# A change to a kernel

A Trainium2 kernel in raw Bass. Each change is traced through the code before it is run; then its result is given, and at the end why.

## The inputs

From the reference program:

~~~python
kernel_name = 'mk_perceiver_d1_seqx_r4_9c2898'
~~~

The reference program's inputs, by name, type and shape:

~~~text
x: float32 [16, 64, 1024]
ctx_4096: float32 [16, 1024, 1024]
L0_xattn_x1_scale: float32 [1]
L0_xattn_x1_zp: float32 [1]
L0_xattn_x2_scale: float32 [1]
L0_xattn_x2_zp: float32 [1]
L0_attn_Wqkv: float32 [1024, 1088]
L0_attn_Wo: float32 [1024, 1024]
L0_ffn_weight: float32 [1024, 1024]
L0_ffn_bias: float32 [1024]
L0_ffn_gate_w: float32 [8, 1024]
L0_ffn_in_channel_scale: float32 [8, 1024]
L0_ffn_out_channel_scale: float32 [8, 1024]
~~~

## The kernel

This version passes the check below. Parts that the changes do not touch are left out, as marked.

~~~python
from contextlib import ExitStack
import numpy as np
import concourse.bass as bass
from concourse import mybir
F32 = mybir.dt.float32
F16 = mybir.dt.float16
BF16 = mybir.dt.bfloat16
U8 = mybir.dt.uint8
FP8 = mybir.dt.float8e4
I16 = mybir.dt.int16
I32 = mybir.dt.int32
ALU = mybir.AluOpType
ACT = mybir.ActivationFunctionType
AX = mybir.AxisListType
P = 128
B, S, H = 16, 64, 1024
TILES = B * S // P
NH, D = 32, 32
NQKV = NH * D + 2 * D
KT = H // P
E = 8
HALF = 512
# ... lines 23 to 31 left out
UNITS = 66
def alibi_table():
# ... lines 34 to 38 left out
    t = np.where(d[None, :, None, :] <= 0, t, np.float32(NEG_INF))
    return np.ascontiguousarray(t.reshape(P, NH // 2 * S).astype(np.float32))
def wo_rows(wo):
    halves = wo.reshape(2, 2, 2, 2, 2, D, H).transpose(3, 0, 2, 1, 4, 5, 6)
    return halves.reshape(NH * D, H)
class Step:
# ... lines 45 to 54 stand in the diff
    @staticmethod
    def stages(i):
        return {"N": i + 1 < TILES, "F": 0 <= i < TILES, "M": 1 <= i <= TILES}
    def __init__(self, i):
        self.i = i
        has = self.stages(i)
        self.next, self.front, self.middle = has["N"], has["F"], has["M"]
        self.back = i >= 2
        self.names = [n for r, n in self.order(i) if has[r]]
        self.used = sum(self.stages(k)[r] for k in range(-1, i) for r, _ in self.order(k))
    def is_step(self, *steps):
        return self.i in steps
    def bank(self, name):
        return (self.used + self.names.index(name)) % 2
    def turn(self, name):
        return (self.used + self.names.index(name)) // 2
    def last_bank(self, back):
        return (self.used + 1 + back) % 2
    def turns_before(self, bank):
        return (self.used + 1 - bank) // 2
class Chain:
    def __init__(self, e, sem):
        self.e, self.sem, self.n = e, sem, 0
    def link(self, ins):
        ins.then_inc(self.sem, 1)
        self.n += 1
        self.e.wait_ge(self.sem, self.n)
def run_steps(first_half, second_half):
    second_half(Step(-1))
    for i in range(TILES + 2):
        first_half(Step(i))
        second_half(Step(i))
# ... lines 87 to 94 stand in the diff
            return ctx.enter_context(nc.sbuf_tensor(name, shape, dt))
        def sem(name):
            return ctx.enter_context(nc.semaphore(name))
        Wqkv = [sb(f"Wqkv_{p}", [P, KT, NQKV], F16) for p in ("hi", "lo")]
        Wo_hl = sb("Wo", [P, 2, KT, H], F16)
        Wo = [Wo_hl[:, p] for p in range(2)]
        sgn = sb("sgn", [P, KT, H], FP8)
        under_wo = Wo_hl[:, :, :, :].rearrange("p a k n -> p (a k n)").bitcast(F32)
        under_sgn = sgn[:, :, :].rearrange("p k n -> p (k n)").bitcast(F32)
# ... lines 104 to 116 stand in the diff
        quant = sb("quant", [P, 4], F32)
        (qS1, qZ1, qS2, qZ2) = (quant[:, k:k + 1] for k in range(4))
# ... lines 119 to 121 left out
        ring = sb("ring", [P, RING, 2 * H], F32)
# ... lines 123 to 126 left out
        X = [sb(f"X{k}", [P, H], F32) for k in range(2)]
        XN = sb("XN", [P, H], F32)
        X2 = sb("X2", [P, H], F32)
# ... lines 130 to 134 left out
        ln2T = sb("ln2T", [P, KT, P], F32)
# ... lines 136 to 140 left out
        Pr = sb("Pr", [P, 2, NH // 2 * S], F32)
        PT = [sb(f"PT_{p}", [P, 2, HALF], F16) for p in ("hi", "lo")]
        tok = sb("tok", [P, H], F32)
        st = [sb(f"st{k}", [P, 2, 6], F32) for k in range(3)]
        small = sb("small", [P, 21], F32)
        mv = [small[:, 2 * k:2 * k + 2] for k in range(3)]
        rstd = [small[:, 6 + 2 * k:8 + 2 * k] for k in range(3)]
        rowsum = small[:, 15:17]
# ... lines 149 to 153 left out
        rT = sb("rT", [4 * E, P], F16)
        C = ctx.enter_context(nc.psum_tensor("C", [P, 2, HALF], F32))
        T = ctx.enter_context(nc.psum_tensor("T", [P, 2, HALF], F32))
        R = ctx.enter_context(nc.psum_tensor("R", [P, 4, HALF], F32))
        s_quant = sem("s_quant")
        s_const = sem("s_const")
        s_alibi = sem("s_alibi")
        s_bias = sem("s_bias")
        s_warm = sem("s_warm")
        s_ld = [sem(f"s_ld{k}") for k in range(RING)]
# ... lines 164 to 173 stand in the diff
        s_ctx = sem("s_ctx")
        s_st = [sem(f"s_st{k}") for k in range(3)]
        s_rstd = [sem(f"s_rstd{k}") for k in range(3)]
        s_a = sem("s_a")
        s_row = sem("s_row")
        s_xc = sem("s_xc")
# ... lines 180 to 202 left out
        s_Ta = sem("s_Ta")
# ... lines 204 to 226 left out
        x_v = x.rearrange("b s h -> (b s) h").rearrange("(t p) h -> t p h", p=P)
# ... lines 228 to 238 left out
        def subtract_max(e, t, h, b):
            rows = Pr[:, b, h * HALF:(h + 1) * HALF].rearrange("p (g k) -> p g k", k=S)
            e.wait_ge(s_mx, t * 4 + 2 * h + b + 1)
            e.tensor_tensor(rows, rows, mx[:, b, 8 * h:8 * h + 8].unsqueeze(2).broadcast_to([P, 8, S]),
# ... lines 243 to 250 stand in the diff
            def load_piece(slot, use, dst, src):
                at_least(e, s_rf[slot], use)
                e.dma_start(dst, src).then_inc(s_ld[slot], 16)
            def load_context(t, first, count):
                for c in range(first, first + count):
                    pair, b = divmod(c, 2)
# ... lines 257 to 275 stand in the diff
                if s.is_step(0):
                    for k in range(KT):
                        e.dma_start(wqkv_raw[k], wqkv_v[:, k, :]).then_inc(s_lw[k], 16)
                if s.is_step(1):
                    for k in range(KT // 2):
                        load_piece(k, weight_uses("wo"), weight_piece(k), wo_v[:, 2 * k:2 * k + 2, :])
                    for k in range(KT // 2):
                        load_piece(k, weight_uses("ffn"), weight_piece(k), wt_v[:, 2 * k:2 * k + 2, :])
                    e.dma_start(bias_sb[:, :], bias.rearrange("(o n) -> o n", o=1)
# ... lines 285 to 291 stand in the diff
            chain = Chain(e, s_pool)
            link = chain.link
            e.memset(rs[:, 3:4], 0.0).then_inc(s_warm, 1)
            e.memset(bfill[:, BRING * H // 2:], BASE_PAIR).then_inc(s_fill, 1)
            for m in (ident, ident_h):
                link(e.memset(m[:, :], 0.0))
# ... lines 298 to 301 left out
            for h in range(2):
                link(e.memset(vbd[0][h * S:(h + 1) * S, :, 2 * D + h:2 * D + h + 1], 1.0))
            for k, value in enumerate((-0.5, EPS)):
                link(e.memset(consts[:, k:k + 1], value))
            e.nop().then_inc(s_init, 1)
            def inv_std(k, t):
                e.wait_ge(s_st[k], t + 1)
# ... lines 309 to 322 stand in the diff
                    subtract_max(e, s.i - 1, 1, 1)
                if s.is_step(1):
                    inv_std(1, s.i)
                for n in range(2):
                    if s.back:
# ... lines 328 to 330 left out
                            e.wait_ge(s_x2b, s.i - 1)
                        e.tensor_tensor(X2[:, cols], X2[:, cols], XL[:, cols], ALU.add).then_inc(s_y, 1)
# ... lines 333 to 339 stand in the diff
                if s.middle:
                    if s.is_step(1):
# ... lines 342 to 365 stand in the diff
                before = (t - 1) * 4 + 4 if c < 2 else (t - 1) * 4 + c // 2 + 1
                at_least(e, s_ctx, before if c < BRING else t * 4 + 1)
                e.activation(b8[:, c % BRING, :], ring[:, slot, :], ACT.Identity, scale=qR2,
                             bias=qZ2).then_inc(s_rf[slot], 1)
            def wqkv_hi(first, count):
                for k in range(first, first + count):
                    e.wait_ge(s_lw[k], 16)
                    e.activation(Wqkv[0][:, k, :], wqkv_raw[k], ACT.Identity, scale=C_W).then_inc(s_whi, 1)
            def wo_hi(k):
                e.wait_ge(s_ld[k], (weight_uses("wo") + 1) * 16)
                if k == 0:
                    e.wait_ge(s_wlo, KT)
                e.activation(Wo[0][:, 2 * k:2 * k + 2, :], weight_piece(k), ACT.Identity, scale=C_W)\
                    .then_inc(s_whi, 1)
            def sign(k):
                e.wait_ge(s_ld[k], (weight_uses("ffn") + 1) * 16)
                e.activation(sgn[:, 2 * k:2 * k + 2, :], weight_piece(k), ACT.Sign, scale=1.0,
                             saturate=False).then_inc(s_rf[k], 1)
            def exp(s, h, b):
                m = s.i - 1
                cols = slice(h * HALF, (h + 1) * HALF)
                e.wait_ge(s_sub[b], m * 2 + h + 1)
                e.activation(Pr[:, b, cols], Pr[:, b, cols], ACT.Exp).then_inc(s_exp, 1)
# ... lines 389 to 399 left out
            def pt_hi(s, h, b):
                n = (s.i - 1) * 4 + 2 * h + b
                e.wait_ge(s_PT, n + 1)
                at_least(e, s_pv, n - 1)
                hi_part(PT[0][:, b, :], T[:, s.bank(f"PT{h}{b}"), :], 1.0, s_pthi)
            def ta_hi(s, h):
                m = s.i - 1
                e.wait_ge(s_Ta, m * 2 + h + 1)
# ... lines 408 to 417 left out
            def kv_copy(s):
# ... lines 419 to 423 left out
                at_least(e, s_pv, s.i * 4)
                for b in range(2):
                    for h in range(2):
                        last = e.activation(vbd[0][h * S:(h + 1) * S, b, h * D:(h + 1) * D],
                                            C[b * S:(b + 1) * S, 0, D:2 * D], ACT.Identity, scale=dq)
                last.then_inc(s_vhi, 1)
# ... lines 430 to 437 stand in the diff
                e.wait_ge(s_qT, s.i * 2 + c + 1)
                if c == 0:
                    at_least(e, s_sc, s.i * 2)
                hi_part(qT[0][:, :, 4 * c:4 * c + 4, :].rearrange("p b g t -> p b (g t)"),
                        R[:, 2 + c, :].rearrange("p (b q) -> p b q", b=2), dq, s_qhi)
# ... lines 443 to 449 stand in the diff
                                        T[:, s.bank("Tk"), 0:P].rearrange("p (b k) -> p b k", b=2),
                                        ACT.Identity, scale=pair_sb[:, j:j + 1])
                last.then_inc(s_khi, 1)
            def t0_copy(s):
                bank = s.bank("T0")
                e.wait_ge(s_T0, s.i + 2)
                at_least(e, s_ctx, s.i * 4 + 4)
                e.activation(aT[:, :, :].rearrange("p k t -> p (k t)"), T[:, bank, :].bitcast(F16),
                             ACT.Identity).then_inc(s_free[bank], 1)
            def router_exp(s):
                m = s.i - 1
                e.wait_ge(s_nmx, m + 1)
                e.activation(rt[:, E:2 * E], rt[:, 0:E], ACT.Exp, bias=rs[:, 0:1]).then_inc(s_rexp, 1)
            def rt_copy(s):
# ... lines 464 to 466 left out
                hi_part(rT[:, :], T[0:4 * E, s.bank("rT"), :].bitcast(F16)[:, 0:P], 1.0,
                        s_free[s.bank("rT")])
            def xs_hi(s, c):
# ... lines 470 to 472 left out
                    e.wait_ge(s_qT, s.i * 2 + 2)
# ... lines 474 to 493 stand in the diff
                    conv(s.i, 6)
                if b:
                    outscale_copy(s)
                if m:
                    exp(s, 0, 0)
                    exp(s, 0, 1)
                    pt_hi(s, 0, 0)
                    pt_hi(s, 0, 1)
                if s.is_step(2):
# ... lines 503 to 560 stand in the diff
                if s.is_step(-1):
                    return entry()
                if s.is_step(0):
                    return second_half_0(s)
                if s.is_step(1):
# ... lines 566 to 572 stand in the diff
                    pt_hi(s, 1, 0)
                    pt_hi(s, 1, 1)
                if f:
                    conv(s.i, 7)
# ... lines 577 to 616 left out
        def _(e):
            chain = Chain(e, s_dve)
            link = chain.link
            def lo_part(dst, src, hi, scale, done):
                if scale == 1.0:
                    e.tensor_tensor(dst, src, hi, ALU.subtract).then_inc(done, 1)
                else:
                    e.scalar_tensor_tensor(dst, src, scale, hi, ALU.mult, ALU.subtract)\
                        .then_inc(done, 1)
            e.memset(bfill[:, 0:BRING * H // 2], BASE_PAIR).then_inc(s_fill, 1)
            e.wait_ge(s_quant, 4 * 16)
            link(e.reciprocal(qR2, qS2))
            link(e.tensor_scalar(qZ2s, qZ2, BASE, None, ALU.add))
            e.tensor_tensor(qS12, qS1, qS2, ALU.mult).then_inc(s_prep, 1)
            e.wait_ge(s_prep, 1)
            link(e.reciprocal(qR1, qS1))
            link(e.tensor_scalar(zi32[:, :], qZ1, 0.0, 255.0, ALU.max, ALU.min))
            link(e.tensor_copy(qZi, zi32[:, :]))
            link(e.tensor_tensor(qF, qZi, qZ1, ALU.subtract))
            link(e.tensor_scalar(zflag[:, :], qF, 0.0, None, ALU.not_equal))
# ... lines 637 to 642 left out
            e.tensor_copy(zfrac[:, 2, :], qT2.broadcast_to([P, S])).then_inc(s_prep, 1)
            e.wait_ge(s_prep, 2)
            def wqkv_lo(first, count):
                for k in range(first, first + count):
                    e.wait_ge(s_whi, k + 1)
                    lo_part(Wqkv[1][:, k, :], wqkv_raw[k], Wqkv[0][:, k, :], C_W, s_wlo)
            def wo_lo(first, count):
                for k in range(first, first + count):
# ... lines 651 to 660 stand in the diff
                for h in halves:
                    half_stats(k, src, h)
                e.sem_inc(s_step, 1)
                e.bn_aggr(mv[k][:, :], st[k][:, :, :].rearrange("p a s -> p (a s)")).then_inc(s_st[k], 1)
            def norm(k, t, src, ins_done):
                e.wait_ge(s_rstd[k], t + 1)
# ... lines 667 to 691 stand in the diff
                e.wait_ge(s_xc, s.i + 1)
                e.scalar_tensor_tensor(src[:, :], C[:, :, :].rearrange("p a n -> p (a n)"), qS12,
                                       src[:, :], ALU.mult, ALU.add).then_inc(s_x1, 1)
                e.wait_ge(s_x1, s.i + 1)
                stats(1, src)
            def norm1(s):
                if s.back:
                    e.wait_ge(s_y, (s.i - 1) * 2)
                norm(1, s.i, X[s.i % 2], lambda ins: ins.then_inc(s_xl1, 1))
            def t1_lo(s, c):
                bank = s.bank(f"T1{c}")
                e.wait_ge(s_t1hi, s.i * 2 + c + 1)
                sl = slice(4 * c, 4 * c + 4)
                lo_part(T16[1][:, sl, :].rearrange("p k t -> p (k t)"), T[:, bank, :],
                        T16[0][:, sl, :].rearrange("p k t -> p (k t)"), C_LN, s_free[bank])
# ... lines 707 to 729 left out
            def scores_in(t, h, b):
                e.wait_ge(s_sc, t * 2 + b + 1)
                if t == 0:
                    e.wait_ge(s_alibi, 16)
                at_least(e, s_PT, t * 4)
                cols = slice(h * HALF, (h + 1) * HALF)
                e.scalar_tensor_tensor(Pr[:, b, cols], R[:, 2 * b + h, :], SCALE, alibi_sb[:, cols],
                                       ALU.mult, ALU.add).then_inc(s_stt, 1)
            def row_max(t, h, b):
                e.wait_ge(s_stt, t * 4 + 2 * h + b + 1)
                e.tensor_reduce(mx[:, b, 8 * h:8 * h + 8], Pr[:, b, h * HALF:(h + 1) * HALF]
                                .rearrange("p (g k) -> p g k", k=S), AX.X, ALU.max).then_inc(s_mx, 1)
            def pt_lo(s, h, b):
                bank = s.bank(f"PT{h}{b}")
                e.wait_ge(s_pthi, (s.i - 1) * 4 + 2 * h + b + 1)
                lo_part(PT[1][:, b, :], T[:, bank, :], PT[0][:, b, :], 1.0, s_free[bank])
            def attn_rows(s, h, b):
                n = (s.i - 1) * 4 + 2 * h + b
                e.wait_ge(s_pv, n + 1)
                at_least(e, s_an, n)
                u = R[:, 2 * b + h, 0:4 * UNITS].rearrange("p (u w) -> p u w", w=UNITS)
                link(e.reciprocal(rcp[:, :, :], u[:, :, 2 * D:UNITS]))
                o = tok[:, (2 * b + h) * 256:(2 * b + h + 1) * 256]
                e.tensor_tensor(o.rearrange("p (u h d) -> p u h d", u=4, h=2),
                                u[:, :, 0:2 * D].rearrange("p u (h d) -> p u h d", h=2),
                                rcp[:, :, :].unsqueeze(3).broadcast_to([P, 4, 2, D]),
                                ALU.mult).then_inc(s_an, 1)
            def ta_lo(s, h):
                bank = s.bank(f"Ta{h}")
                e.wait_ge(s_tahi, (s.i - 1) * 2 + h + 1)
                for b in range(2):
                    last = e.scalar_tensor_tensor(
                        attT_half(1, h)[:, b, :, :],
                        T[:, bank, b * 256:(b + 1) * 256].rearrange("p (g t) -> p g t", t=S),
                        C_ATT, attT_half(0, h)[:, b, :, :], ALU.mult, ALU.subtract)
                last.then_inc(s_free[bank], 1)
            def x2(s, n):
                m = s.i - 1
# ... lines 768 to 775 stand in the diff
                e.wait_ge(s_x2, m * 2 + n + 1)
                if n == 0:
                    half_stats(2, X2, 0)
                else:
                    stats(2, X2, (1,))
            def norm2(s):
# ... lines 782 to 786 left out
                norm(2, m, X2, lambda ins: ins.then_inc(s_xl2, 1))
            def router_max(s):
                m, bank = s.i - 1, s.bank("rl")
                e.wait_ge(s_rl, m + 1)
                e.tensor_copy(rt[:, 0:E], T[:, bank, 0:E]).then_inc(s_free[bank], 1)
                e.wait_ge(s_free[bank], s.turn("rl") + 1)
                e.tensor_reduce(rs[:, 0:1], rt[:, 0:E], AX.X, ALU.max, negate=True).then_inc(s_nmx, 1)
# ... lines 794 to 804 left out
            def xs(s, c):
                m, bank, sl = s.i - 1, s.bank(f"is{c}"), slice(4 * c, 4 * c + 4)
                e.wait_ge(s_is, m * 2 + c + 1)
                rows = ln2T[:, sl, :].rearrange("p k t -> p (k t)")
# ... lines 809 to 814 left out
            def result(s, n):
# ... lines 816 to 819 left out
                e.scalar_tensor_tensor(XL[:, cols], R[:, 2 + n, :], 1.0 / C_XS, XL[:, cols],
# ... lines 821 to 826 stand in the diff
                    scores_in(s.i - 1, 1, 1)
# ... lines 828 to 842 stand in the diff
                    pt_lo(s, 1, 0)
# ... lines 844 to 889 stand in the diff
                scores_in(s.i, 0, 0)
                scores_in(s.i, 0, 1)
                router_max(s)
                router_probs(s)
                row_max(s.i, 0, 0)
                subtract_max(e, s.i, 0, 0)
# ... lines 896 to 898 left out
                xs_lo(s, 1)
# ... lines 900 to 906 stand in the diff
                    return second_half_1(s)
                if f:
                    x1(s)
                if m:
                    ta_lo(s, 1)
# ... lines 912 to 918 stand in the diff
                    t1_lo(s, 0)
                    t1_lo(s, 1)
# ... lines 921 to 924 left out
                def second_norm():
# ... lines 926 to 932 stand in the diff
                    q_lo(s, 0)
# ... lines 934 to 957 left out
        def _(e):
            e.wait_ge(s_init, 1)
            e.wait_ge(s_prep, 2)
            uneven = e.alloc_register("uneven")
            e.reg_load(uneven, zflag[0:1, 0:1])
            low, high = range(KT // 2), range(KT // 2, KT)
# ... lines 964 to 975 left out
            def t0(s):
                bank = bank_for(s, "T0")
                e.wait_ge(s_a, s.i + 2)
                rows = a16[:, :].rearrange("p (c k) -> p k c", k=KT)
                for k in range(KT):
                    last = e.transpose(T[:, bank, :].bitcast(F16)[:, k * P:(k + 1) * P],
                                       rows[:, k, :], ident_h[:, :])
                last.then_inc(s_T0, 1)
            def context(t, pair, s=None):
# ... lines 985 to 997 left out
                def rows(k):
# ... lines 999 to 1004 left out
                products(1, rows(1), False, pair == 3).then_inc(s_ctx, 1)
# ... lines 1006 to 1010 left out
            def t1(s):
                e.wait_ge(s_xl1, s.i + 1)
                for c in range(2):
                    transposes(s, f"T1{c}", [XL[:, k * P:(k + 1) * P] for k in range(4 * c, 4 * c + 4)],
                               s_T1)
# ... lines 1016 to 1027 left out
            def query(s, n, ks=range(KT)):
                if n == 0 and k_low(ks):
                    at_least(e, s_an, s.i * 4)
                for k in ks:
                    rows = [t[:, k, :].rearrange("p (b t) -> p b t", b=2) for t in T16]
                    for g in range(4):
                        dst = R[:, 2 + n, :].rearrange("p (b g t) -> p g b t", b=2, t=S)[:, g]
# ... lines 1035 to 1046 left out
            def scores(s, b):
# ... lines 1048 to 1051 left out
                for pair in range(4):
                    for x, y in ((0, 0), (0, 1), (1, 0)):
                        for r in range(2):
                            rows = slice(64 * r, 64 * r + 64)
# ... lines 1056 to 1067 left out
            def pv(s, h, b):
# ... lines 1069 to 1078 left out
                for n in range(4):
                    dst = R[:, 2 * b + h, n * UNITS:(n + 1) * UNITS]
# ... lines 1081 to 1087 left out
            def project(s, n, ks):
# ... lines 1089 to 1094 left out
                for k in ks:
                    if s.is_step(1) and n == 0:
                        e.wait_ge(s_rf[k // 2], weight_uses("wo") + 1)
# ... lines 1098 to 1116 left out
            def router_t(s):
                bank = bank_for(s, "rT")
                e.wait_ge(s_rst, s.i)
                e.transpose(T[0:4 * E, bank, :].bitcast(F16)[:, 0:P],
                            rstack[:, :, :].rearrange("p a e -> p (a e)"), ident_h[:, :])\
                    .then_inc(s_rT, 1)
            def inscale(s, c):
                bank = bank_for(s, f"is{c}")
# ... lines 1125 to 1131 stand in the diff
                                    start=True, stop=True)
# ... lines 1133 to 1144 left out
            def ffn(s, n, ks):
                for k in ks:
                    for part in range(2):
                        last = e.matmul(R[:, 2 + n, :], T16[part][:, k, :],
                                        sgn[:, k, n * HALF:(n + 1) * HALF],
# ... lines 1150 to 1169 stand in the diff
                    context(s.i, 2)
                if b:
                    outscale(s, 0)
                    ffn(s, 0, low)
# ... lines 1174 to 1198 left out
            def entry(s):
                t0(s)
                context(s.i + 1, 0, s)
                context(s.i + 1, 1)
            def second_half_0(s):
                t1(s)
                for k in range(KT):
# ... lines 1206 to 1215 stand in the diff
                kv(s)
                ta(s, 0)
                query(s, 0)
# ... lines 1219 to 1225 stand in the diff
                project(s, 1, high)
                scores(s, 0)
# ... lines 1228 to 1238 stand in the diff
                    return entry(s)
                if s.is_step(0):
                    return second_half_0(s)
                if s.is_step(1):
# ... lines 1243 to 1270 left out
                if n:
                    context(s.i + 1, 1)
                if m:
                    inscale(s, 1)
                if f:
# ... lines 1276 to 1296 stand in the diff
            for n, a in arrays.items()]
    out = nc.dram_tensor("out", (B, S, H), F32, kind="ExternalOutput").ap()
    build(nc, *args, out)
    r = run_bass_kernel_spmd(nc, [arrays], core_ids=[0])
    return r.results[0]["out"]
~~~

## The check

Each version is built for the chip and then run in the instruction-level simulator with its race detector on. The run must end, and the outputs must be finite and agree with the reference within bounds. A version can fail by a data race, a semaphore race, a deadlock, NaN or inf, wrong values, a read of memory that it has not written, or a refusal by the build. The simulator fills memory that was never written with NaN and refuses most reads of bytes that still belong to an earlier tile.

## Change 1, to the kernel above

~~~diff
--- before.py
+++ after.py
@@ -45,10 +45,10 @@
     T_ORDER = [("M", "PT00"), ("M", "PT01"), ("M", "PT10"), ("M", "PT11"), ("M", "Ta0"), ("M", "Ta1"),
                ("F", "T10"), ("F", "T11"), ("M", "T20"), ("M", "T21"), ("F", "Tk"), ("M", "rl"),
                ("N", "T0"), ("M", "rT"), ("M", "is0"), ("M", "is1")]
+    T_ORDER_0 = [("N", "T0"), ("F", "T10"), ("F", "T11"), ("F", "Tk")]
     T_ORDER_1 = [("M", "PT00"), ("M", "PT01"), ("M", "PT10"), ("M", "PT11"), ("F", "T10"), ("F", "T11"),
-                 ("M", "Ta0"), ("M", "Ta1"), ("F", "Tk"), ("N", "T0"), ("M", "T20"), ("M", "T21"),
-                 ("M", "rl"), ("M", "rT"), ("M", "is0"), ("M", "is1")]
-    T_ORDER_0 = [("F", "T10"), ("F", "T11"), ("N", "T0"), ("F", "Tk")]
+                 ("M", "Ta0"), ("M", "Ta1"), ("F", "Tk"), ("M", "T20"), ("M", "T21"),
+                 ("M", "rl"), ("N", "T0"), ("M", "rT"), ("M", "is0"), ("M", "is1")]
     @classmethod
     def order(cls, i):
         return {0: cls.T_ORDER_0, 1: cls.T_ORDER_1}.get(i, cls.T_ORDER)
@@ -87,8 +87,7 @@
 def at_least(e, sem, value):
     if value > 0:
         e.wait_ge(sem, value)
-def build(nc, x, context, s1_in, z1_in, s2_in, z2_in, wqkv, wo, w_t, bias, gate_t, in_scale,
-          out_scale, alibi, part_mask, pair_mask, out):
+def build(nc, x, context, wqkv, wo, w_t, bias, quant_in, small_in, scales_in, alibi, out):
     ctx = ExitStack()
     with ctx:
         def sb(name, shape, dt):
@@ -104,13 +103,13 @@
         wqkv_raw = [under_wo[:, k * NQKV:(k + 1) * NQKV] for k in range(KT - 1)] + [under_sgn[:, 0:NQKV]]
         alibi_sb = sb("alibi_sb", [P, NH // 2 * S], F32)
         bias_sb = sb("bias_sb", [P, H], F32)
-        gate_sb = sb("gate_sb", [P, KT, E], F32)
-        insc = sb("insc", [4 * E, H], F16)
-        outsc = sb("outsc", [4 * E, H], F16)
+        small_sb = sb("small_sb", [P, 4 + KT * E], F32)
+        gate_sb = small_sb[:, 4:].rearrange("p (k e) -> p k e", e=E)
+        mask_sb, pair_sb = small_sb[0:4 * E, 0:2], small_sb[:, 2:4]
+        scales = sb("scales", [4 * E, 2, H], F16)
+        insc, outsc = scales[:, 0, :], scales[:, 1, :]
         ident = sb("ident", [P, P], F32)
         ident_h = sb("ident_h", [P, P], F16)
-        mask_sb = sb("mask_sb", [4 * E, 2], F32)
-        pair_sb = sb("pair_sb", [P, 2], F32)
         zfrac = sb("zfrac", [P, 3, S], BF16)
         zflag = sb("zflag", [P, 1], I32)
         consts = sb("consts", [P, 2], F32)
@@ -164,10 +163,10 @@
         s_rf = [sem(f"s_rf{k}") for k in range(RING)]
         s_lw = [sem(f"s_lw{k}") for k in range(KT)]
         s_x = sem("s_x")
+        s_xa = sem("s_xa")
         s_out = sem("s_out")
         s_init = sem("s_init")
         s_prep = sem("s_prep")
-        s_prepa = sem("s_prepa")
         s_whi = sem("s_whi")
         s_wlo = sem("s_wlo")
         s_fill = sem("s_fill")
@@ -243,8 +242,7 @@
                             ALU.subtract).then_inc(s_sub[b], 1)
         def attT_half(part, h):
             return attT[part][:, 4 * h:4 * h + 4, :].rearrange("p g (b t) -> p b g t", b=2)
-        in_raw = X2[0:4 * E, :]
-        out_raw = ln2T[0:4 * E, :, :].rearrange("p k t -> p (k t)")
+        scales_raw = Pr[0:4 * E, :, :]
         block = ctx.enter_context(nc.Block())
         @block.sync
         def _(e):
@@ -257,19 +255,15 @@
                     src = ctx_v[t * 2 + b:t * 2 + b + 1, :, pair * 2 * H:(pair + 1) * 2 * H]
                     load_piece(c % RING, uses(t, c), ring[:, c % RING, :],
                                src.rearrange("o p n -> (o p) n"))
-            def load_constants():
-                for dst, src in ((mask_sb[:, :], part_mask), (pair_sb[:, :], pair_mask),
-                                 (gate_sb[:, :, :], gate_t.rearrange("(k p) e -> p k e", p=P))):
-                    e.dma_start(dst, src).then_inc(s_const, 16)
-                for dst, src in ((in_raw, in_scale), (out_raw, out_scale)):
-                    for k in range(4):
-                        e.dma_start(dst[k * E:(k + 1) * E, :], src).then_inc(s_const, 16)
+            e.dma_start(quant[:, :], quant_in).then_inc(s_quant, 16)
             def first_half(s):
                 if not s.front:
                     return
                 load_context(s.i, 0, 4)
                 if s.is_step(0):
-                    load_constants()
+                    e.dma_start(X[1][:, :], x_v[1]).then_inc(s_xa, 16)
+                    e.dma_start(small_sb[:, :], small_in).then_inc(s_const, 16)
+                    e.dma_start(scales_raw, scales_in).then_inc(s_const, 16)
                 if s.is_step(1):
                     e.dma_start(alibi_sb[:, :], alibi).then_inc(s_alibi, 16)
                 load_context(s.i, 4, 4)
@@ -285,7 +279,6 @@
                                 .broadcast_to([P, H])).then_inc(s_bias, 16)
             run_steps(first_half, lambda s: None)
             e.wait_ge(s_out, 16 * TILES)
-        SMALL_CONST = 16 * (3 + 8)
         dq = 1.0 / (C_W * C_LN)
         @block.gpsimd
         def _(e):
@@ -309,14 +302,10 @@
                 link(e.tensor_tensor(rstd[k][:, 0:1], mv[k][:, 1:2], consts[:, 1:2], ALU.add))
                 e.tensor_tensor(rstd[k][:, 1:2], rstd[k][:, 0:1], consts[:, 0:1], ALU.pow)\
                     .then_inc(s_rstd[k], 1)
-            def prepare_scales(k):
-                raw, sc = ((in_raw, insc), (out_raw, outsc))[k]
-                e.wait_ge(s_prepa, k + 1)
-                high, low = (mask_sb[:, n:n + 1].broadcast_to([4 * E, H]) for n in range(2))
-                link(e.tensor_tensor(raw, raw, sc[:, :], ALU.subtract))
-                link(e.tensor_tensor(raw, raw, low, ALU.mult))
-                link(e.tensor_tensor(sc[:, :], sc[:, :], high, ALU.mult))
-                e.tensor_tensor(sc[:, :], sc[:, :], raw, ALU.add).then_inc(s_prep, 1)
+            def with_row_sum(t, src):
+                e.wait_ge(s_row, t + 1)
+                e.tensor_tensor(X[t % 2][:, :], src[:, :], rowsum[:, 1:2].broadcast_to([P, H]), ALU.add)\
+                    .then_inc(s_xc, 1)
             def first_half(s):
                 if s.middle:
                     subtract_max(e, s.i - 1, 0, 1)
@@ -333,7 +322,9 @@
             def second_half(s):
                 if s.front and not s.is_step(1):
                     inv_std(1, s.i)
-                if s.next:
+                if s.is_step(-1):
+                    inv_std(0, 0)
+                elif s.next and not s.is_step(0):
                     inv_std(0, s.i + 1)
                 if s.middle:
                     inv_std(2, s.i - 1)
@@ -342,24 +333,21 @@
                         e.wait_ge(s_bias, 16)
                     e.wait_ge(s_xl2, s.i)
                     e.tensor_tensor(X2[:, :], X2[:, :], bias_sb[:, :], ALU.add).then_inc(s_x2b, 1)
-                if s.next:
-                    e.wait_ge(s_row, s.i + 2)
+                if s.is_step(-1):
+                    with_row_sum(0, X[0])
+                    inv_std(0, 1)
+                    with_row_sum(1, X[1])
+                elif s.next and not s.is_step(0):
                     at_least(e, s_x2, s.i * 2)
-                    e.tensor_tensor(X[(s.i + 1) % 2][:, :], XN[:, :],
-                                    rowsum[:, 1:2].broadcast_to([P, H]), ALU.add)\
-                        .then_inc(s_xc, 1)
-                if s.is_step(-1):
-                    prepare_scales(0)
-                    prepare_scales(1)
+                    with_row_sum(s.i + 1, XN)
             run_steps(first_half, second_half)
         @block.scalar
         def _(e):
             def hi_part(dst, src, scale, done):
                 e.activation(dst, src, ACT.Identity, scale=scale).then_inc(done, 1)
-            def load_x(s):
-                at_least(e, s_xc, s.i + 1)
-                e.dma_start(XN[:, :], x_v[s.i + 1:s.i + 2].rearrange("o p h -> (o p) h"))\
-                    .then_inc(s_x, 16)
+            def load_x(t):
+                e.wait_ge(s_xc, t)
+                e.dma_start(XN[:, :], x_v[t]).then_inc(s_x, 16)
             def conv(t, c):
                 slot, use = c % RING, uses(t, c)
                 e.wait_ge(s_ld[slot], (use + 1) * 16)
@@ -430,8 +418,6 @@
             def t2_copy(s, c):
                 m = s.i - 1
                 e.wait_ge(s_T2, m * 2 + c + 1)
-                if s.is_step(1) and c == 0:
-                    e.wait_ge(s_prep, 4)
                 hi_part(ln2T[:, 4 * c:4 * c + 4, :].rearrange("p k t -> p (k t)"),
                         T[:, s.bank(f"T2{c}"), :], 1.0, s_free[s.bank(f"T2{c}")])
             def q_hi(s, c):
@@ -443,7 +429,7 @@
             def k_hi(s):
                 e.wait_ge(s_Tk, s.i + 1)
                 if s.is_step(0):
-                    e.wait_ge(s_const, SMALL_CONST)
+                    e.wait_ge(s_const, 32)
                 at_least(e, s_sc, s.i * 2)
                 for j in range(2):
                     last = e.activation(kbd[0][:, :, j * S:(j + 1) * S],
@@ -474,20 +460,23 @@
                 if c == 0 and not s.front:
                     e.wait_ge(s_ffn, m * 2)
                 hi_part(T16[0][:, 4 * c:4 * c + 4, :], ln2T[:, 4 * c:4 * c + 4, :], 1.0, s_xshi)
-            for n, scalar in enumerate((s1_in, z1_in, s2_in, z2_in)):
-                e.dma_start(quant[:, n:n + 1], scalar.rearrange("(o c) -> o c", o=1).broadcast_to([P, 1]))\
-                    .then_inc(s_quant, 16)
-            load_x(Step(-1))
+            e.dma_start(X[0][:, :], x_v[0]).then_inc(s_xa, 16)
             e.wait_ge(s_warm, 1)
             e.wait_ge(s_fill, 2)
             e.activation(rs[:, 2:3], rs[:, 3:4], ACT.Identity)
             e.wait_ge(s_prep, 1)
+            def first_half_1(s):
+                conv(s.i, 6)
+                exp(s, 0, 0)
+                exp(s, 0, 1)
+                pt_hi(s, 0, 0)
+                pt_hi(s, 0, 1)
+                conv(s.i, 7)
             def first_half(s):
                 f, m, b = s.front, s.middle, s.back
                 if s.is_step(1):
-                    conv(s.i, 6)
-                    conv(s.i, 7)
-                elif s.is_step(2):
+                    return first_half_1(s)
+                if s.is_step(2):
                     conv(s.i, 4)
                     conv(s.i, 5)
                 elif f:
@@ -503,58 +492,60 @@
                     conv(s.i, 6)
             def entry():
                 s = Step(-1)
-                conv(s.i + 1, 0)
-                conv(s.i + 1, 1)
-                conv(s.i + 1, 2)
+                conv(0, 0)
+                conv(0, 1)
+                conv(0, 2)
                 t0_copy(s)
-                conv(s.i + 1, 3)
-                conv(s.i + 1, 4)
-                conv(s.i + 1, 5)
+                conv(0, 3)
+                conv(0, 4)
+                conv(0, 5)
             def second_half_0(s):
-                load_x(s)
-                conv(s.i, 7)
-                wqkv_hi(0, 3)
+                conv(0, 7)
+                wqkv_hi(0, 2)
+                t0_copy(s)
+                wqkv_hi(2, 2)
                 t1_hi(s, 0)
                 t1_hi(s, 1)
-                wqkv_hi(3, 5)
+                wqkv_hi(4, 4)
                 for c in range(4):
-                    conv(s.i + 1, c)
+                    conv(1, c)
                 kv_copy(s)
                 q_hi(s, 0)
                 q_hi(s, 1)
                 k_hi(s)
-                t0_copy(s)
-                conv(s.i + 1, 4)
-                conv(s.i + 1, 5)
+                conv(1, 4)
+                conv(1, 5)
             def second_half_1(s):
-                load_x(s)
+                load_x(2)
                 exp(s, 1, 0)
                 exp(s, 1, 1)
                 pt_hi(s, 1, 0)
                 pt_hi(s, 1, 1)
+                wo_hi(0)
                 t1_hi(s, 0)
                 t1_hi(s, 1)
-                wo_hi(0)
+                wo_hi(1)
                 kv_copy(s)
                 ta_hi(s, 0)
+                wo_hi(2)
                 ta_hi(s, 1)
-                wo_hi(1)
-                wo_hi(2)
+                wo_hi(3)
                 q_hi(s, 0)
                 k_hi(s)
-                wo_hi(3)
+                sign(0)
+                sign(1)
                 q_hi(s, 1)
-                for k in range(4):
-                    sign(k)
-                t0_copy(s)
+                sign(2)
+                sign(3)
+                conv(2, 0)
                 t2_copy(s, 0)
                 t2_copy(s, 1)
-                conv(s.i + 1, 0)
+                conv(2, 1)
                 router_exp(s)
-                conv(s.i + 1, 1)
+                t0_copy(s)
                 rt_copy(s)
-                conv(s.i + 1, 2)
-                conv(s.i + 1, 3)
+                conv(2, 2)
+                conv(2, 3)
                 xs_hi(s, 0)
                 xs_hi(s, 1)
             def second_half(s):
@@ -566,7 +557,7 @@
                     return second_half_1(s)
                 f, m, b, n = s.front, s.middle, s.back, s.next
                 if n:
-                    load_x(s)
+                    load_x(s.i + 1)
                 if m:
                     exp(s, 1, 0)
                     exp(s, 1, 1)
@@ -651,10 +642,14 @@
                     e.wait_ge(s_whi, KT + k + 1)
                     hi, lo = (w[:, 2 * k:2 * k + 2, :] for w in Wo)
                     lo_part(lo, weight_piece(k), hi, C_W, s_rf[k])
-            def prepare_scales():
-                e.wait_ge(s_const, SMALL_CONST)
-                e.tensor_copy(insc[:, :], in_raw).then_inc(s_prepa, 1)
-                e.tensor_copy(outsc[:, :], out_raw).then_inc(s_prepa, 1)
+            def scales_hi():
+                e.wait_ge(s_const, 32)
+                link(e.tensor_copy(scales[:, :, :], scales_raw))
+                link(e.tensor_tensor(scales_raw, scales_raw, scales[:, :, :], ALU.subtract))
+            def scales_by_part():
+                link(e.tensor_scalar(scales_raw, scales_raw, mask_sb[:, 1:2], None, ALU.mult))
+                e.scalar_tensor_tensor(scales[:, :, :], scales[:, :, :], mask_sb[:, 0:1], scales_raw,
+                                       ALU.mult, ALU.add).then_inc(s_prep, 1)
             def half_stats(k, src, h):
                 link(e.bn_stats(st[k][:, h, :], src[:, h * HALF:(h + 1) * HALF]))
             def stats(k, src, halves=(0, 1)):
@@ -667,25 +662,30 @@
                 ins = e.tensor_scalar(XL[:, :], src[:, :], mv[k][:, 0:1], rstd[k][:, 1:2],
                                       ALU.subtract, ALU.mult)
                 ins_done(ins)
-            def norm0(s, between=lambda: None):
-                t = s.i + 1
-                if s.middle:
-                    e.wait_ge(s_Ta, s.i * 2)
+            def norm0(t, between=lambda: None):
+                if t > 1:
+                    e.wait_ge(s_Ta, (t - 1) * 2)
                 e.wait_ge(s_rstd[0], t + 1)
-                link(e.tensor_scalar(tok[:, :], XN[:, :], mv[0][:, 0:1], rstd[0][:, 1:2],
+                link(e.tensor_scalar(tok[:, :], x_in(t)[:, :], mv[0][:, 0:1], rstd[0][:, 1:2],
                                      ALU.subtract, ALU.mult))
                 between()
                 at_least(e, s_T0, t)
                 link(e.tensor_scalar(aq, tok[:, :], qR1, qZ1, ALU.mult, ALU.add))
                 link(e.tensor_scalar(aq, aq, 0.0, 255.0, ALU.max, ALU.min))
+                at_least(e, s_xc, t)
                 e.tensor_scalar(a16[:, :], aq, qZi, None, ALU.subtract, ALU.add,
                                 accum_out=rowsum[:, 0:1]).then_inc(s_a, 1)
                 e.wait_ge(s_a, t + 1)
                 e.tensor_scalar(rowsum[:, 1:2], rowsum[:, 0:1], qKf, qC, ALU.add, ALU.mult)\
                     .then_inc(s_row, 1)
-            def stats0(s):
-                e.wait_ge(s_x, (s.i + 2) * 16)
-                stats(0, XN)
+            def x_in(t):
+                return X[t] if t < 2 else XN
+            def stats0(t):
+                if t < 2:
+                    e.wait_ge(s_xa, 32)
+                else:
+                    e.wait_ge(s_x, (t - 1) * 16)
+                stats(0, x_in(t))
             def x1(s):
                 src = X[s.i % 2]
                 e.wait_ge(s_ctx, s.i * 4 + 4)
@@ -768,8 +768,6 @@
                 src = X[(s.i - 1) % 2]
                 e.wait_ge(s_wo, m * 2 + n + 1)
                 at_least(e, s_out, m * 16)
-                if s.is_step(1) and n == 0:
-                    e.wait_ge(s_prep, 3)
                 cols = slice(n * HALF, (n + 1) * HALF)
                 e.scalar_tensor_tensor(X2[:, cols], R[:, n, :], 1.0 / (C_W * C_ATT), src[:, cols],
                                        ALU.mult, ALU.add).then_inc(s_x2, 1)
@@ -821,6 +819,8 @@
                                        ALU.mult, ALU.mult).then_inc(s_fe, 1)
             def first_half(s):
                 f, m, b = s.front, s.middle, s.back
+                if s.is_step(1):
+                    return first_half_1(s)
                 if m:
                     scores_in(s.i - 1, 1, 0)
                     row_max(s.i - 1, 0, 1)
@@ -828,15 +828,11 @@
                     row_max(s.i - 1, 1, 0)
                     subtract_max(e, s.i - 1, 1, 0)
                     row_max(s.i - 1, 1, 1)
-                if s.is_step(1):
-                    x1(s)
                 if m:
                     pt_lo(s, 0, 0)
                     pt_lo(s, 0, 1)
                 if b:
                     result(s, 0)
-                if s.is_step(1):
-                    norm1(s)
                 if m:
                     attn_rows(s, 0, 0)
                     attn_rows(s, 0, 1)
@@ -844,46 +840,64 @@
                     pt_lo(s, 1, 1)
                 if b:
                     result(s, 1)
-                if s.is_step(1):
-                    t1_lo(s, 0)
-                    t1_lo(s, 1)
-                elif m:
+                if m:
                     ta_lo(s, 0)
-                if m:
                     attn_rows(s, 1, 0)
                     attn_rows(s, 1, 1)
-            def entry(s):
-                stats0(s)
-                norm0(s)
-                prepare_scales()
+            def entry():
+                stats0(0)
+                norm0(0)
+                stats0(1)
+                scales_hi()
+                norm0(1)
+                scales_by_part()
             def second_half_0(s):
                 x1(s)
                 norm1(s)
-                wqkv_lo(0, 2)
+                wqkv_lo(0, 1)
                 t1_lo(s, 0)
                 t1_lo(s, 1)
-                wqkv_lo(2, 6)
-                stats0(s)
-                norm0(s)
+                wqkv_lo(1, 7)
                 v_lo(s)
                 q_lo(s, 0)
                 q_lo(s, 1)
                 k_lo(s)
-                scores_in(s.i, 0, 0)
-                scores_in(s.i, 0, 1)
-                row_max(s.i, 0, 0)
-                subtract_max(e, s.i, 0, 0)
+                scores_in(0, 0, 0)
+                scores_in(0, 0, 1)
+                row_max(0, 0, 0)
+                subtract_max(e, 0, 0, 0)
+            def first_half_1(s):
+                row_max(0, 0, 1)
+                scores_in(0, 1, 0)
+                row_max(0, 1, 0)
+                subtract_max(e, 0, 1, 0)
+                scores_in(0, 1, 1)
+                row_max(0, 1, 1)
+                pt_lo(s, 0, 0)
+                pt_lo(s, 0, 1)
+                attn_rows(s, 0, 0)
+                attn_rows(s, 0, 1)
+                pt_lo(s, 1, 0)
+                pt_lo(s, 1, 1)
+                x1(s)
+                attn_rows(s, 1, 0)
+                attn_rows(s, 1, 1)
+                norm1(s)
+                wo_lo(0, 1)
+                t1_lo(s, 0)
+                t1_lo(s, 1)
             def second_half_1(s):
                 v_lo(s)
                 ta_lo(s, 0)
+                wo_lo(1, 1)
                 ta_lo(s, 1)
-                wo_lo(0, 2)
+                wo_lo(2, 1)
                 q_lo(s, 0)
                 k_lo(s)
-                wo_lo(2, 2)
+                wo_lo(3, 1)
                 q_lo(s, 1)
-                stats0(s)
-                norm0(s)
+                stats0(2)
+                norm0(2)
                 x2(s, 0)
                 x2(s, 1)
                 norm2(s)
@@ -900,7 +914,7 @@
             def second_half(s):
                 f, m, n = s.front, s.middle, s.next
                 if s.is_step(-1):
-                    return entry(s)
+                    return entry()
                 if s.is_step(0):
                     return second_half_0(s)
                 if s.is_step(1):
@@ -912,7 +926,7 @@
                 if f:
                     norm1(s)
                 if n:
-                    stats0(s)
+                    stats0(s.i + 1)
                 if m:
                     x2(s, 0)
                 if f:
@@ -926,7 +940,7 @@
                     if m:
                         norm2(s)
                 if n:
-                    norm0(s, second_norm)
+                    norm0(s.i + 1, second_norm)
                 else:
                     second_norm()
                 if f:
@@ -1125,7 +1139,7 @@
                 if c == 0:
                     emptied(s, "rT")
                     if s.is_step(1):
-                        e.wait_ge(s_prep, 4)
+                        e.wait_ge(s_prep, 3)
                 for k in range(4):
                     at = (4 * c + k) * P
                     last = e.matmul(T[:, bank, k * P:(k + 1) * P], insc[:, at:at + P], rT[:, :],
@@ -1150,20 +1164,26 @@
                                         start=k == 0 and part == 0, stop=k == KT - 1 and part == 1)
                 if k == KT - 1:
                     last.then_inc(s_ffn, 1)
+            def first_half_0(s):
+                context(0, 2)
+                t0(s)
+                context(0, 3)
             def first_half_1(s):
-                context(s.i, 2)
+                context(1, 2)
                 pt(s, 0, 0)
                 pt(s, 0, 1)
-                context(s.i, 3)
                 pv(s, 0, 0)
                 pv(s, 0, 1)
+                context(1, 3)
                 pt(s, 1, 0)
                 pt(s, 1, 1)
-                t1(s)
                 pv(s, 1, 0)
                 pv(s, 1, 1)
+                t1(s)
             def first_half(s):
                 f, m, b = s.front, s.middle, s.back
+                if s.is_step(0):
+                    return first_half_0(s)
                 if s.is_step(1):
                     return first_half_1(s)
                 if f:
@@ -1206,10 +1226,9 @@
                     kv(s, [k])
                     query(s, 0, [k])
                     query(s, 1, [k])
-                t0(s)
                 tk(s)
-                context(s.i + 1, 0, s)
-                context(s.i + 1, 1)
+                context(1, 0, s)
+                context(1, 1)
                 scores(s, 0)
                 scores(s, 1)
             def second_half_1(s):
@@ -1219,7 +1238,6 @@
                 ta(s, 1)
                 tk(s)
                 query(s, 1)
-                t0(s)
                 project(s, 0, low)
                 project(s, 1, low)
                 project(s, 0, high)
@@ -1228,11 +1246,12 @@
                 scores(s, 1)
                 t2(s)
                 router(s)
+                t0(s)
                 router_t(s)
                 inscale(s, 0)
                 inscale(s, 1)
-                context(s.i + 1, 0, s)
-                context(s.i + 1, 1)
+                context(2, 0, s)
+                context(2, 1)
             def second_half(s):
                 f, m, n = s.front, s.middle, s.next
                 if s.is_step(-1):
@@ -1276,21 +1295,29 @@
                     scores(s, 0)
                     scores(s, 1)
             run_steps(first_half, second_half)
-_INS = ["x", "ctx_4096", "L0_xattn_x1_scale", "L0_xattn_x1_zp", "L0_xattn_x2_scale",
-        "L0_xattn_x2_zp", "L0_attn_Wqkv", "L0_attn_Wo", "L0_ffn_weight", "L0_ffn_bias",
-        "L0_ffn_gate_w", "L0_ffn_in_channel_scale", "L0_ffn_out_channel_scale"]
+_INS = ["x", "ctx_4096", "L0_attn_Wqkv", "L0_attn_Wo", "L0_ffn_weight", "L0_ffn_bias"]
+_SCALARS = ["L0_xattn_x1_scale", "L0_xattn_x1_zp", "L0_xattn_x2_scale", "L0_xattn_x2_zp"]
+def small_table(gate_w):
+    t = np.zeros((P, 4 + KT * E), np.float32)
+    rows = np.arange(P)
+    t[:4 * E, 0] = rows[:4 * E] // E % 2 == 0
+    t[:4 * E, 1] = rows[:4 * E] // E % 2 == 1
+    t[:, 2] = rows // D % 2 == 0
+    t[:, 3] = rows // D % 2 == 1
+    t[:, 4:] = gate_w.T.reshape(KT, P, E).transpose(1, 0, 2).reshape(P, KT * E)
+    return t
 def kernel(**inputs):
     import concourse.bacc as bacc
     from concourse.bass_utils import run_bass_kernel_spmd
     arrays = {n: np.asarray(inputs[n]) for n in _INS}
-    for n in ("L0_ffn_weight", "L0_ffn_gate_w"):
-        arrays[n] = arrays[n].T
+    arrays["L0_ffn_weight"] = arrays["L0_ffn_weight"].T
     arrays["L0_attn_Wo"] = wo_rows(arrays["L0_attn_Wo"])
+    quant = np.concatenate([np.asarray(inputs[n]).reshape(1) for n in _SCALARS])
+    arrays["quant_in"] = np.tile(quant[None, :], (P, 1))
+    arrays["small_in"] = small_table(np.asarray(inputs["L0_ffn_gate_w"]))
+    scales = [np.asarray(inputs[n]) for n in ("L0_ffn_in_channel_scale", "L0_ffn_out_channel_scale")]
+    arrays["scales_in"] = np.tile(np.stack(scales, axis=1), (4, 1, 1))
     arrays["alibi"] = alibi_table()
-    high = (np.arange(4 * E) // E % 2 == 0).astype(np.float32)
-    arrays["part_mask"] = np.stack([high, 1 - high], axis=1)
-    first = (np.arange(P) // D % 2 == 0).astype(np.float32)
-    arrays["pair_mask"] = np.stack([first, 1 - first], axis=1)
     arrays = {n: np.ascontiguousarray(a) for n, a in arrays.items()}
     nc = bacc.Bacc("TRN2", target_bir_lowering=False, num_devices=1)
     args = [nc.dram_tensor(n, a.shape, mybir.dt.from_np(a.dtype), kind="ExternalInput").ap()
~~~

### Trace

1. Hunks in order.
 - T orders: `T_ORDER_0` now puts T0 first. `T_ORDER_1` moves T0 after rl. These set PSUM T banks.
 - `build` signature: three packed inputs (`quant_in`, `small_in`, `scales_in`).
 - SBUF: `small_sb` holds mask, pair and gate; `scales` holds insc and outsc.
 - Semaphores: `s_xa` is new, `s_prepa` is gone.
 - `scales_raw` moves to `Pr[0:32]`.
 - Sync queue: one quant DMA, X[1], small and scales loads; `SMALL_CONST` is gone.
 - GpSimd: `prepare_scales` is gone and `with_row_sum` is new, with a split for the entry.
 - ScalarE: `load_x(t)`; the four quant DMAs are removed and X[0] is loaded; `wait_ge(s_prep, 4)` is removed in `t2_copy`; `k_hi` waits for `s_const` 32; the order of steps 0 and 1 changes.
 - VectorE: `scales_hi`, `scales_by_part`, `norm0(t)`, `stats0(t)`, `first_half_1`; the `s_prep` 3 wait in `x2` is removed.
 - TensorE: `s_prep` 3 in `inscale`, `first_half_0`, and t0 moved.
 - Host: tables and argument list.

2. Arguments. The dictionary order is the six names of `_INS`, then quant_in, small_in, scales_in, alibi. The signature reads `x, context, wqkv, wo, w_t, bias, quant_in, small_in, scales_in, alibi, out`. All ten match in order.
 Shapes: quant_in is [128,4], and so is `quant`. small_in is [128, 4+64], and so is `small_sb`. scales_in stacks two [8,1024] arrays into [8,2,1024] and tiles them to [32,2,1024]. `Pr[0:32]` is [32,2,16*64=1024]. The shapes agree.

3. Space. `small_sb` takes (4+64)*4 = 272 bytes per partition, against 256+8+8 = 272 before. `scales` takes 2*1024*2 = 4096 bytes, against 2048+2048. There is no growth.

4. Table contents. Column 0 is `rows // E % 2 == 0` on 32 rows and column 1 its complement, as `high` and `1 - high` were. Columns 2 and 3 are the old pair mask. The gate: `gate_w.T.reshape(KT, P, E).transpose(1, 0, 2)` gives row k*128+p at [p,k], the same as "(k p) e -> p k e". Values are preserved.

5. T banks. `used` at step 0 is 1, since step -1 has only T0. At step -1 T0 has bank 0. At step 0 T0 has (1+0)%2 = 1, T10 bank 0, T11 bank 1, Tk bank 0. The TensorE order is t0 in `first_half_0`, t1, then tk, which fits the list. ScalarE runs `t0_copy` before `t1_hi`, so bank 1 is freed before T11 needs it. At step 1, t0 comes after `router(s)` and before `router_t`, as in the list; ScalarE runs `router_exp`, `t0_copy`, `rt_copy`. The orders agree on both sides.

6. Does `t0_copy` at step 0 wait on something later? It waits for `s_ctx` 4, which comes from context(0,3), issued right after t0. That context needs conv(0,6) and conv(0,7), which stand in ScalarE's first half and at the head of `second_half_0`, before `t0_copy`. No cycle appears here.

7. Entry on VectorE and GpSimd. VectorE: stats0(0), norm0(0), stats0(1), scales_hi, norm0(1), scales_by_part. GpSimd: inv_std(0,0), with_row_sum(0), inv_std(0,1), with_row_sum(1).
 - norm0(0) waits for s_rstd[0] 1, which needs s_st[0] 1 from stats0(0).
 - with_row_sum(0) needs s_row 1, from norm0(0).
 - inv_std(0,1) needs s_st[0] 2, from stats0(1), which precedes norm0(1).
 - norm0(1) rewrites `rowsum[:, 0:1]` after s_xc 1; rowsum[:,1:2] is rewritten later still, so GpSimd's read is done.
 - norm0(1) also waits for s_T0 1 before touching a16; TensorE's entry t0 gives it.
 X[0] is overwritten in place by with_row_sum(0) only after s_row 1, behind VectorE's reads of it.

8. X inputs. `s_xa` gets 16 from X[0] on the ScalarE queue and 16 from X[1] on the sync queue. The wait is for the full 32, so both have landed whatever the completion order. XN: load_x(2) waits for s_xc 2, and stats0(2) waits for (2-1)*16 = 16. The counts fit.

9. s_const: two DMAs give 32, and VectorE and k_hi both wait for 32. s_prep: 1 and 2 in the preamble, then 3 from scales_by_part. The removed GpSimd increments had made 3 and 4; inscale now asks for 3, which arrives.
 The removed waits in `t2_copy` and `x2` protected raw data in ln2T and X2, no longer used for it. In `Pr`, the first new overwrite is scores_in(0,0,0) on VectorE, far behind the last read in scales_by_part on that FIFO engine, with s_sc 1 and linked waits between.

10. Operand legality: scalar operands `mask_sb[:, 1:2]` and `[:, 0:1]` are [32,1] fp32 in SBUF and start at partition 0, like the [32,2,1024] tensors. No rule is broken.

11. Who raises `s_quant`, and to what? The removed ScalarE loop was `for n, scalar in enumerate((s1_in, z1_in, s2_in, z2_in))` with `.then_inc(s_quant, 16)`: four DMAs, 64 in all. The new sync line is `e.dma_start(quant[:, :], quant_in).then_inc(s_quant, 16)`, standing outside `first_half` and any loop: one DMA, 16 in all.
 The waiter on VectorE, before the two reciprocals, is `e.wait_ge(s_quant, 4 * 16)`. Is it touched? The VectorE hunks begin at old line 651 (`wo_lo`); the last hunk before it covers old lines 566 to 572. This line lies between, so it stays at 64.

12. Could another increment supply 48? In the old kernel the four DMAs alone met 64, and the printed lines show no other increment. Left-out lines are unchanged and, in a passing kernel, had no need to add any. The semaphore stays at 16.

13. Consequences of the wait. VectorE has only done its `bfill` memset before it. `s_prep` stays 0. ScalarE stops at `e.wait_ge(s_prep, 1)`, TensorE at `e.wait_ge(s_prep, 2)`. VectorE never reaches stats0(0), so s_st[0] stays 0 and GpSimd stops in inv_std(0,0). Sync stops when a ring slot needs s_rf, or at the latest at `s_out` 16*8 = 128. Every engine is blocked for ever.

14. Weighing. Banks, tables, shapes, X loads and the scale preparation hold by the printed lines. The one fault is the wait for 64 on a semaphore that one DMA raises to 16. It is met in the preamble on every schedule. The forecast is a hang.

Verdict before the run: it deadlocks (chance of passing: 3 in 100).

### Result

The version deadlocked.

~~~text
DeadlockException: Deadlock detected!
simulate(): machine quiescent with 29 timeline(s) still parked — deadlock:
  core 0 I-1234: parked on SemWait { wait: SyncWait { sync_type: semaphore, id: 100, ant_name: Some("s_quant"), wait_mode: sem_ge_imm, wait_value: Some(64), wait_reg: None }, receive_overhead_ns: 7 }
  core 0 I-237: parked on SemWait { wait: SyncWait { sync_type: semaphore, id: 130, ant_name: Some("s_st0"), wait_mode: sem_ge_imm, wait_value: Some(1), wait_reg: None }, receive_overhead_ns: 35 }
[cut]
~~~

## Trying a fix

Step 11 found this fault. The message's first line is VectorE parked on `s_quant` for 64, which the single `quant_in` DMA raises only to 16; `s_st0` waiting for 1 is GpSimd's `inv_std(0, 0)` behind it. The remaining parked timelines are cut. The stale wait must count one DMA.

~~~diff
--- before.py
+++ after.py
@@ -616,5 +616,5 @@
                         .then_inc(done, 1)
             e.memset(bfill[:, 0:BRING * H // 2], BASE_PAIR).then_inc(s_fill, 1)
-            e.wait_ge(s_quant, 4 * 16)
+            e.wait_ge(s_quant, 16)
             link(e.reciprocal(qR2, qS2))
             link(e.tensor_scalar(qZ2s, qZ2, BASE, None, ALU.add))
~~~

One DMA fills all four columns of `quant` and gives the full 16, so the wait now ends after the data has landed. VectorE then raises `s_prep`, which frees ScalarE and TensorE, and reaches `stats0(0)`. The hang came before almost all reordered work, so a fault in the new bank orders, the scales in `Pr` or the later waits could still show. The printed counts for `s_xa`, `s_const`, `s_prep` and `s_xc` agree, which makes a pass likely. Chance of passing: 89 in 100.

The patched version passed the check.

The run confirms that VectorE now gets past the preamble and that the reordered steps run to the end with agreeing outputs in the simulator; the patched version was not run on a chip. The patch cures the fault: the wait covers the whole load of `quant` and adds no order. It gives up nothing of the change. The moved `T0` and the scales in `Pr` were tested only together.

## Why change 1 failed

The deciding rule, that a wait's value must be one that the increments can reach, comes from the code. The Trainium skill's page "DMA: Bandwidth & Descriptors" says that the full 16 of one DMA means all its data has landed, and its page "Debugging Trainium Hangs" lists unsatisfiable semaphore waits as a cause of hangs. Before the change, four loads met the wait exactly. A chip would be expected to hang as well.

The trace in hindsight. The forecast was right. Steps 11 and 12 decided it and hold. Step 13 also named GpSimd's stop in `inv_std(0, 0)`, which the second line of the message bears out: a wait on `s_st0` for 1.

Step 12 rested partly on left-out lines when it ruled out another source of 48; the parked wait settles that for the failing run.

The T bank order, the entry order and the moved scales in steps 5 to 9 were argued from printed lines, but the failing run did not get that far. The patched version ran through them and passed, which supports those steps together, in the simulator only.

To carry over. When a change alters how many increments a semaphore gets, as by merging several DMAs into one, recount them and compare the total with every wait on that semaphore, including waits on other engines that the diff does not show.
